# A change to a kernel

A Trainium2 kernel in raw Bass. Each change is traced through the code before it is run; then its result is given, and at the end why.

## The inputs

From the reference program:

~~~python
kernel_name = 'mk_audio_tower_d2_tok_audfeat256_r4_0ecc2e'
~~~

The reference program's inputs, by name, type and shape:

~~~text
x: float32 [8, 4, 750]
L0_tok_conv_w: float32 [9, 4, 4, 3]
L0_tok_conv_b: float32 [9, 4]
L0_tok_bn_gamma: float32 [9, 4]
L0_tok_bn_beta: float32 [9, 4]
L0_tok_bn_mean: float32 [9, 4]
L0_tok_bn_var: float32 [9, 4]
L0_tok_out_w: float32 [64, 4, 1]
L0_tok_out_b: float32 [64]
L0_attn_Q: float32 [8, 32, 64]
L0_attn_K: float32 [8, 32, 64]
L0_attn_VO: float32 [8, 64, 64]
L0_ffn_gate_w: float32 [64, 8]
L0_ffn_gate_b: float32 [8]
L0_ffn_w1: float32 [8, 64, 256]
L0_ffn_b1: float32 [8, 256]
L0_ffn_w2: float32 [8, 256, 64]
L0_ffn_b2: float32 [8, 64]
L1_attn_pos_phases: float32 [4096, 32]
L1_attn_window_deltas: float32 [5]
L1_attn_mc_w: float32 [64, 64]
L1_attn_mc_b: float32 [64]
L1_attn_hop_w1: float32 [96, 64]
L1_attn_hop_b1: float32 [64]
L1_attn_hop_w2: float32 [64, 132]
L1_attn_hop_b2: float32 [132]
L1_attn_cpe_w: float32 [64, 32]
L1_attn_cpe_b: float32 [32]
L1_attn_ve_w: float32 [64, 64]
L1_attn_ve_b: float32 [64]
L1_attn_kce_w: float32 [64, 64]
L1_attn_kce_b: float32 [64]
L1_attn_ksk_w1: float32 [128, 64]
L1_attn_ksk_b1: float32 [64]
L1_attn_ksk_w2: float32 [64, 32]
L1_attn_ksk_b2: float32 [32]
L1_attn_sg_w1: float32 [64, 32]
L1_attn_sg_b1: float32 [32]
L1_attn_sg_w2: float32 [32, 1]
L1_attn_sg_b2: float32 [1]
L1_attn_ln_g: float32 [64]
L1_attn_ln_b: float32 [64]
L1_attn_out_w: float32 [64, 64]
L1_attn_out_b: float32 [64]
L1_ffn_router_w1: float32 [64, 32]
L1_ffn_router_b1: float32 [32]
L1_ffn_router_w2: float32 [32, 6]
L1_ffn_router_b2: float32 [6]
L1_ffn_expert_w1: float32 [6, 64, 64]
L1_ffn_expert_b1: float32 [6, 64]
L1_ffn_expert_w2: float32 [6, 64, 64]
L1_ffn_expert_b2: float32 [6, 64]
L1_ffn_expert_w3: float32 [6, 64, 64]
L1_ffn_expert_b3: float32 [6, 64]
~~~

## The kernel

This version passes the check below. Parts that the changes do not touch are left out, as marked.

~~~python
from contextlib import ExitStack
import concourse.bass as bass
import numpy as np
from concourse import mybir
F32 = mybir.dt.float32
BF16 = mybir.dt.bfloat16
U32 = mybir.dt.uint32
ALU = mybir.AluOpType
ACT = mybir.ActivationFunctionType
AX = mybir.AxisListType.X
B, CIN, L, D = 8, 4, 750, 64
NP, NJ, R = 4, 6, 125
NT, NG = NP * NJ, NP * NJ * 2
HALF = L // 2
NB, KT = 9, 3
NS, SEG = 3, 250
HEADS, QR = 8, 32
E0, F0 = 8, 256
# ... lines 19 to 31 left out
GB, CVB, KSB, GTB, AOB, LNG, LNB, OB, RB2, EB3, WD = (
    0, 8, 264, 392, 394, 658, 722, 786, 850, 856, 1240)
NBIAS = 1245
def build(nc, t, out):
    with ExitStack() as ctx:
        ctx.enter_context(nc.allow_non_contiguous_dma(reason="small weights are laid out on their way in"))
        def sb(name, shape, dt=F32):
            return ctx.enter_context(nc.sbuf_tensor(name, shape, dt))[tuple(slice(None) for _ in shape)]
        psum = ctx.enter_context(nc.psum_tensor("psum", [128, 8, 512], F32))
        bank = [psum[:, i, :] for i in range(8)]
        xbuf = nc.dram_tensor("expert_in", [E0 * ROWS, D], F32, kind="Internal").ap()
        ybuf = nc.dram_tensor("expert_out", [E0 * ROWS, D], F32, kind="Internal").ap()
        H = sb("H", [R, NP, NJ, 2, D])
        XN = sb("XN", [R, NP, NJ, 2, D])
# ... lines 46 to 51 stand in the diff
        zero1 = sb("zero1", [128, 1])
        lnst = sb("lnst", [R, 4, NP, 2 * NJ])
        bias = sb("bias", [128, NBIAS])
# ... lines 55 to 61 left out
        wall = sb("wall", [128, sum(n for _, n in WCOLS)])
        W, at = {}, 0
# ... lines 64 to 66 left out
        qkp = sb("qkp", [128, 2, 2, HEADS * QR])
# ... lines 68 to 74 left out
        def view(at, shape, dt=F32, parts=128):
            n = int(np.prod(shape))
            w = n if dt != BF16 else (n + 1) // 2
            assert at + w <= ASIZE, (at, shape)
            v = arena[0:parts, at:at + w]
            if dt != F32:
                v = v.bitcast(dt)
            if len(shape) > 1:
                dims = [f"d{i}" for i in range(len(shape))]
                v = v.rearrange(f"p ({' '.join(dims)}) -> p {' '.join(dims)}", **dict(zip(dims[1:], shape[1:])))
            return v, at + w
        Fw, at = view(0, [NB * KT, 160], parts=96)
        Wout, at = view(at, [NS * B, D], parts=96)
        P4, at = view(at, [256], parts=4)
        W96, at = view(at, [256], parts=96)
        xc, at = view(at, [SEG], parts=96)
        xs, at = view(at, [SEG], parts=96)
        xr, at = view(at, [SEG], parts=96)
        bmask, at = view(at, [B], parts=96)
        m24, at = view(at, [NS * B], parts=96)
        R4, at = view(at, [96], parts=4)
        bn, at = view(at, [3, NB], parts=96)
        ppt, at = view(at, [NJ * R], parts=PP)
        outb, at = view(at, [D], parts=R)
        phases, at = view(at, [NJ * PP + WN], parts=R)
        ppx, at = view(at, [NJ, PP], parts=R)
        qload, at = view(at, [2, 2, 192])
        voload, at = view(at, [2, 4, D])
        early = [("hop1b", 128), ("kskb", 128), ("kcet", 128), ("kce", 64), ("kb1", 1), ("kceb", 1)]
        wearly, at = view(at, [sum(n for _, n in early)])
        col = 0
# ... lines 106 to 108 left out
        zeros = XN[:, 0].rearrange("r j a d -> r (j a d)")[:, 0:512]
        PAR, OW = NB * CIN * KT, NB * CIN * KT + 5 * NB
# ... lines 111 to 129 stand in the diff
        XSQ, at = view(at, [NJ, D], parts=R)
        lnb, at = view(at, [4, NJ], parts=R)
        LG, at = view(at, [NJ, E0], parts=R)
        LD, at = view(at, [NJ, E0], parts=R)
        EQ, at = view(at, [NJ, E0], parts=R)
        OH, at = view(at, [NJ, E0], parts=R)
        SO, at = view(at, [NJ + 1, E0], parts=R)
        PX, at = view(at, [NJ, E0], parts=R)
        r1, at = view(at, [9, NJ], parts=R)
        w1p, at = view(0, [E0, F0])
        w2e, at = view(at, [E0, 2, D])
        XB, at = view(at, [4, 8, 128], parts=R)
        XBT, at = view(at, [4, ROWS])
        HM, at = view(at, [2, 2, 2, CAP])
        YT, at = view(at, [4, ROWS])
# ... lines 145 to 147 left out
        HG, at = view(0, [2 * L])
        KG, at = view(at, [2 * L])
        SG, at = view(at, [2 * L])
        CX, at = view(at, [2 * L])
        CV, at = view(at, [3 * NJ, 2, 2, D], parts=R)
        TC, at = view(at, [6 * NJ, PH, PP], parts=R)
        TK, at = view(at, [3 * NJ, 2, 2, PP], parts=R)
        SC, at = view(at, [6 * NJ, PH, PP], parts=R)
        SK, at = view(at, [3 * NJ, 2, 2, PP], parts=R)
        QQ = TC.rearrange("r g h p -> r g (h p)")
        FF = SC.rearrange("r g h p -> r g (h p)")
        QF, at = view(at, [8, 2 * R])
        PT, at = view(at, [4, 4, PH, PP], parts=R)
        UV, at = view(at, [2, 4, PP], parts=R)
        UT, at = view(at, [2, 4, PP], parts=R)
        SM, at = view(at, [4, 2, 2, R], parts=R)
        ST, at = view(at, [2, NJ, 2, D])
        WS, at = view(at, [NG * PH], parts=R)
        WA, at = view(at, [3, NG * PH], parts=R)
        WE, at = view(at, [2 * NJ * PH, WN], parts=R)
        WX, at = view(at, [2 * NJ * PH, WN], parts=R)
        GA, at = view(at, [6, NG], parts=R)
        hdl, at = view(at, [WN], parts=R)
        pos1, at = view(at, [L])
        assert at <= ASIZE - 3 * 768, at
        e1w, at = view(0, [2, 3, 128])
        e2w, at = view(at, [3, 128])
        e3w, at = view(at, [3, 128])
        RH, at = view(at, [NP * L])
        H1, at = view(at, [4, HALF])
        H2, at = view(at, [3, NP * L])
        GL, at = view(at, [NG, E1], parts=R)
        GE, at = view(at, [NG, E1], parts=R)
        GO, at = view(at, [NG, E1], parts=R)
        GC, at = view(at, [NG, E1], parts=R)
        GW, at = view(at, [NG, E1], parts=R)
        g1, at = view(at, [8, NG], parts=R)
        YO, at = view(at, [2, 6, D], parts=R)
        YR, at = view(at, [2, D], parts=R)
        assert at <= ASIZE - 3 * 768, at
        S = {}
        def sem(*names):
            for n in names:
                S[n] = ctx.enter_context(nc.semaphore(n))
        sem(*[f"bank_full{i}" for i in range(8)], *[f"bank_free{i}" for i in range(8)])
        sem(*[f"{what}{k}" for k in range(4) for what in ("centred", "squared", "variance", "normed")])
        sem("dve_chain", "act_chain", "pool_chain")
# ... lines 195 to 202 stand in the diff
            "pos", "cx", "hop_act", "tanh", "width", "gate", "warg", "wexp", "wab", "gc", "rg", "sines", "absd",
            "cosines", "prod", "vsum", "uv", "qf_ready", "ff", "state", "h_pre", "lnx",
# ... lines 205 to 215 left out
        def filled(eng, name):
            k = jobs[name]
            eng.wait_ge(full[k % 8], k // 8 + 1)
# ... lines 219 to 233 left out
        def rows(ap, n):
            return ap.unsqueeze(1).to_broadcast([ap.shape[0], n, ap.shape[1]])
# ... lines 236 to 245 left out
        NU = 4 * B
        mx, im, pos, sums, kept, sl, sx, tx, sy = (r1[:, i, :] for i in range(9))
# ... lines 248 to 279 left out
        for b in range(B):
            if b == 1:
                lns += [(1, 3), (1, 3 + NP)]
            if b:
# ... lines 284 to 339 stand in the diff
            prep.append((qload[:, qk, :, 64:128], t[name].rearrange("(g h) r d -> (h r) g d", g=2)))
        for h2 in range(2):
# ... lines 342 to 385 left out
        def _(pe):
# ... lines 387 to 447 left out
                transposes(0, xn_tile, p, S["normed0"])
            for k in range(len(jobs) - 8, len(jobs)):
# ... lines 450 to 480 stand in the diff
                    pe.wait_ge(S["lnb_done"], ln_at[(k_, b + NP if k_ == 1 else b)] + 1)
                    for i in range(3):
                        last = pe.transpose(ps[:, i * R:(i + 1) * R],
                                            XN[:, p, 3 * h + i].rearrange("r a d -> r (a d)"), ident[0:R, 0:R])
# ... lines 485 to 491 stand in the diff
                                         W["gw"][:, E0 * a:E0 * a + E0], start=True, stop=True)
                elif kind == "pos":
# ... lines 494 to 498 left out
                else:
                    _, b, j, h = job
# ... lines 501 to 563 stand in the diff
            pe.wait_ge(S["xb_loaded"], 16 * 8)
            for e in range(4):
# ... lines 566 to 611 left out
            def hidden(p):
                for h in range(2):
                    emptied(pe, ("xt", 1, p, h))
                for th in range(2):
                    cols = slice(p * L + th * HALF, p * L + (th + 1) * HALF)
# ... lines 617 to 625 left out
            def tokens(p, h):
# ... lines 627 to 630 left out
                for i in range(NJ * p + 3 * h, NJ * p + 3 * h + 3):
                    cols = slice(i * R, (i + 1) * R)
# ... lines 633 to 718 left out
            for p in range(NP):
                emptied(pe, ("xt", 3, p, 0))
                emptied(pe, ("xt", 3, p, 1))
                for th in range(2):
                    cols = slice(p * L + th * HALF, p * L + (th + 1) * HALF)
# ... lines 724 to 766 left out
        def _(sp):
# ... lines 768 to 775 left out
            sp.dma_start(P4[:, OW:OW + D], t["L0_tok_out_w"].rearrange("v c o -> c (v o)")).then_inc(S["dma_conv"], 16)
            sp.dma_start(outb[:, :], t["L0_tok_out_b"].partition_broadcast(R)).then_inc(S["dma_conv"], 16)
            sp.wait_ge(S["zeroed"], 1)
# ... lines 779 to 781 left out
            sp.wait_ge(S["zeroed"], 2)
            for dst, src in prep:
                sp.dma_start(dst, src).then_inc(S["dma_prep"], 16)
# ... lines 785 to 808 stand in the diff
            sp.dma_start(w2e.rearrange("f e h d -> f (e h) d"),
                         t["L0_ffn_w2"].rearrange("e (h f) d -> f (e h) d", h=2)).then_inc(S["w_late"], 16)
            sp.wait_ge(S["scattered"], 16 * NG)
# ... lines 812 to 839 left out
        def _(pool):
            n_ = [0]
            def link(ins):
                n_[0] += 1
                ins.then_inc(S["pool_chain"], 1)
                pool.wait_ge(S["pool_chain"], n_[0])
# ... lines 846 to 870 left out
            pool.memset(qload, 0.0)
# ... lines 872 to 877 stand in the diff
            pool.wait_ge(S["bn_var"], 1)
            pool.tensor_tensor(bn[:, 1, :], bn[:, 0, :], mhalf[0:96, 0:NB], ALU.pow).then_inc(S["bn_rstd"], 1)
            pool.wait_ge(S["vo_ready"], 1)
# ... lines 881 to 884 left out
            ins.then_inc(S["vo_ready"], 1)
            def scale(k, p):
                pool.wait_ge(S[f"variance{k}"], p + 1)
# ... lines 888 to 897 stand in the diff
                pool.memset(XN[:, p, :, :, D - 1:D], 1.0).then_inc(S["v_ready"], 1)
            link(pool.memset(SO[:, NJ, :], 0.0))
            for p in range(2):
                for h in range(2):
                    pool.wait_ge(full[jobs[("xt", 0, p, h)] % 8], jobs[("xt", 0, p, h)] // 8 + 1)
# ... lines 903 to 927 stand in the diff
                elif kind == "ln_mean":
# ... lines 929 to 952 left out
                elif kind == "slots":
# ... lines 954 to 966 left out
                    if b == 0:
                        pool.wait_ge(S["xbuf_zero"], 16 * E0)
                elif kind == "scatter":
                    _, b, j = job
                    p, a = b % NP, b // NP
                    g = b * NJ + j
                    pool.indirect_dma_start(out=xbuf, out_offset=bass.IndirectOffsetOnAxis(ap=slot_in[:, g:g + 1],
                                                                                           axis=0),
# ... lines 975 to 981 stand in the diff
            pool.memset(big[:, 1:2], -1.0e4).then_inc(S["big"], 1)
            pool.memset(YT[:, :, CAP:ROWS], 0.0).then_inc(S["big"], 1)
            pool.wait_ge(S["y_stored"], 16 * 8)
            def gather(p, js=range(NJ)):
                for j in js:
                    for a in range(2):
                        g = a * NT + p * NJ + j
                        pool.indirect_dma_start(
                            out=XN[:, p, j, a, :], out_offset=None, in_=ybuf,
                            in_offset=bass.IndirectOffsetOnAxis(ap=slot_out[:, g:g + 1], axis=0),
                            bounds_check=E0 * ROWS - 1, oob_is_err=False).then_inc(gathered[p], 16)
# ... lines 993 to 1056 left out
        def _(act):
            for i in range(NB):
# ... lines 1059 to 1061 left out
                act.activation(xr, ps[0:96, 0:SEG], ACT.Relu, bias=W96[:, PAR + i:PAR + i + 1]).then_inc(done, 1)
                if i == 4:
                    for qk in range(2):
# ... lines 1065 to 1073 stand in the diff
                    act.activation(W["kcet"][0:64, 64:128], ps[0:64, 0:64], ACT.Copy).then_inc(done, 1)
                    ps2, done2 = filled(act, "kb")
                    act.activation(W["kb"], ps2[:, 0:1], ACT.Identity, bias=W["kb1"]).then_inc(done2, 1)
# ... lines 1077 to 1106 left out
                       .then_inc(done, 1)
            squares(0, 0, xn_flat(0))
# ... lines 1109 to 1157 stand in the diff
                k = jobs[name]
                act.activation(dst, ps[0:dst.shape[0], 0:dst.shape[1]], ACT.Copy).then_inc(done, 1)
            for e in range(4):
                copy_out(("xbt", e, 0), XBT[:, e, 0:4 * R])
            for kind, e in ffn_order:
                if kind == "h1":
                    for a in range(2):
                        for nn in range(2):
                            name = ("h1", e, a, 0, nn)
                            ps, done = filled(act, name)
                            act.activation(HM[:, e % 2, a, 0, nn * CH:(nn + 1) * CH], ps[:, 0:CH], ACT.Relu,
                                           bias=W["b1"][:, 2 * (e + 4 * a):2 * (e + 4 * a) + 1]).then_inc(done, 1)
                elif kind == "y":
                    for nn in range(2):
                        ps, done = filled(act, ("y", e, nn))
                        act.activation(YT[:, e, nn * CH:(nn + 1) * CH], ps[:, 0:CH], ACT.Identity,
                                       bias=W["b2"][:, e:e + 1]).then_inc(done, 1)
# ... lines 1175 to 1256 left out
            for p in range(NP):
                for th in range(2):
                    name = ("rh", p, th)
                    ps, done = filled(act, name)
                    act.activation(RH[0:64, p * L + th * HALF:p * L + (th + 1) * HALF], ps[0:64, 0:HALF], ACT.Relu,
                                   bias=W["rb1"][0:64, :]).then_inc(done, 1)
# ... lines 1263 to 1268 left out
            def hidden_out(layer, x):
                a, p, th, ep = units1[x]
                name = (f"l{layer}", x)
                dst = H1[:, x % 4, :] if layer == 1 else H2[:, ep, p * L + th * HALF:p * L + (th + 1) * HALF]
# ... lines 1273 to 1281 left out
        def _(dve):
            n_ = [0]
            def link(ins):
                n_[0] += 1
                ins.then_inc(S["dve_chain"], 1)
                dve.wait_ge(S["dve_chain"], n_[0])
# ... lines 1288 to 1354 left out
            dve.wait_ge(S["xbuf_zero"], 16 * E0)
            for p in range(2):
                centre(0, p, pairs(H, p), pairs(XN, p))
# ... lines 1358 to 1400 stand in the diff
                    link(dve.tensor_tensor(EQ, LG, over(mx, NJ, E0), ALU.is_equal))
                    link(dve.tensor_tensor(EQ, EQ, rows(iota8, NJ), ALU.mult))
                    link(dve.tensor_reduce(im, EQ, AX, ALU.min))
                    dve.tensor_tensor(OH, rows(iota8, NJ), over(im, NJ, E0), ALU.is_equal).then_inc(S["onehot"], 1)
# ... lines 1405 to 1411 stand in the diff
                    dve.reciprocal(prob[:, NJ * b:NJ * b + NJ], sums).then_inc(S["pos_ready"], 1)
                elif job[0] == "ln_mean":
# ... lines 1414 to 1416 left out
                    dve.reduce_sum(lnb[:, 0, :], H[:, b % NP, :, b // NP, :], AX).then_inc(S["lnb_sum"], 1)
                elif job[0] == "ln_std":
                    dve.wait_ge(S["lnb_x"], ln_at[job[1:3]] + 1)
                    dve.reduce_sum(lnb[:, 2, :], XSQ, AX).then_inc(S["lnb_ssq"], 1)
                elif job[0] == "out":
                    _, b, j, h = job
                    p, a = b % NP, b // NP
# ... lines 1424 to 1432 stand in the diff
            def copy_out(name, dst):
                ps, done = filled(dve, name)
                k = jobs[name]
                dve.tensor_copy(dst, ps[0:dst.shape[0], 0:dst.shape[1]]).then_inc(done, 1)
# ... lines 1437 to 1463 left out
            def running_mean(p):
                for h in range(2):
                    emptied(dve, ("xt", 1, p, h))
                cols, own = slice(p * L, (p + 1) * L), slice(p % 2 * L, p % 2 * L + L)
# ... lines 1468 to 1686 left out
~~~

## The check

Each version is built for the chip and then run in the instruction-level simulator with its race detector on. The run must end, and the outputs must be finite and agree with the reference within bounds. A version can fail by a data race, a semaphore race, a deadlock, NaN or inf, wrong values, a read of memory that it has not written, or a refusal by the build. The simulator fills memory that was never written with NaN and refuses most reads of bytes that still belong to an earlier tile. The race detector takes semaphore waits and drains, with what follows from them, as order. Queue order serves between TensorE's matmuls and transposes, except in the row-tile case below; on another engine it does not order a compute instruction's write after an earlier compute instruction's read, whatever the distance. It also counts as data races, when nothing orders them, two engines on one PSUM bank and 32-partition quadrant, reads included; two matmuls from different row tiles of one tiling mode into one bank and quadrant; and two Pool instructions in which different Q7 cores both read or both write the same 16 partitions, the cores being counted from each operand's start partition. A wait on an engine's compute instruction covers its earlier compute instructions. Most reads of SBUF or PSUM bytes last written under another tensor's name are refused, padding included.

## Change 1, to the kernel above

~~~diff
--- before.py
+++ after.py
@@ -46,6 +46,7 @@
         XT = sb("XT", [128, NP * L])
         ident = sb("ident", [128, 128])
         identb = sb("identb", [128, 128], BF16)
+        onesb = sb("onesb", [128, 128], BF16)
         triu = sb("triu", [128, 128])
         ones = sb("ones", [128, 128])
         mhalf = sb("mhalf", [128, 64])
@@ -111,19 +112,16 @@
         SQ, at_sq = view(ASIZE - 3 * 768, [3, 768], parts=R)
         assert at <= ASIZE - 3 * 768
         PPF = sb("PPF", [128, L])
-        QA, at = view(0, [2, HEADS, L], BF16)
-        QB, at = view(at, [2, HEADS, L], BF16)
-        KA, at = view(at, [2, HEADS, L], BF16)
-        KB, at = view(at, [2, HEADS, L], BF16)
-        SP, at = view(at, [2, 3, L], BF16)
-        RR, at = view(at, [2, HALF])
+        QH, at = view(0, [2, 2, L])
+        KH, at = view(at, [2, 2, L])
+        NS_, at = view(at, [2, HALF + 1], BF16)
         CT, at = view(at, [2, 4, L])
-        PR, at = view(at, [4, L], parts=R)
-        MX, at = view(at, [2, 24], parts=R)
-        M1, at = view(at, [2, 12], parts=R)
-        MR, at = view(at, [2, 12], parts=R)
-        NM, at = view(at, [2, 36], BF16, parts=R)
-        MT, at = view(at, [2, 126], BF16, parts=36)
+        PR, at = view(at, [4, 2, HALF], parts=R)
+        MX, at = view(at, [2, 2, 6], parts=R)
+        M1, at = view(at, [2, 6], parts=R)
+        MR, at = view(at, [2, 6], parts=R)
+        NM, at = view(at, [2, 18], BF16, parts=R)
+        MT, at = view(at, [2, 126], BF16, parts=18)
         RD, at = view(at, [2, 4], parts=R)
         OT, at = view(at, [8, D], parts=R)
         OR, at = view(at, [D], parts=R)
@@ -195,8 +193,8 @@
         sem("zeroed", "dma_conv", "dma_weights", "consts", "w96", "conv_w", "bn_var", "bn_rstd",
             "conv_x", "vo_ready", "xbuf_zero",
             "ppt", "ppf", "trig_r", "trig_done")
-        sem("ring_full", "ring_free", "split1", "resid", "split2", "split3", "qk_dma0", "qk_dma1", "kb_ones", "v_ready",
-            "mx_half", "mx_neg", "shift_in", "shift_out", "shift_dma", "st_done", "exp_done", "pv_done", "ctx_out",
+        sem("ring_full", "ring_free0", "ring_free1", "ring_free2", "v_ready", "mx_ready", "shift_in", "shift_dma0", "shift_dma1",
+            "st_done", "exp_done", "pv_done", "ctx_out",
             "att_h", "lnb_sum", "lnb_x", "lnb_ssq", "lnb_done", "onehot_sum", "pos_ready", "memory", "big_set", "dma_prep")
         sem("late_zero", "w_late", "big", "route_ld", "route_ex", "onehot", "slots", "scattered", "xb_loaded",
             "y_stored", "gathered0", "gathered1", "gathered2", "gathered3",
@@ -284,56 +282,66 @@
                 lns.append((2, b - 1))
         lns.append((2, B - 1))
         ln_at = {x: k for k, x in enumerate(lns)}
-        def ring_jobs(n, c):
+        NQ = 8 * B
+        def place(m):
+            b, u = divmod(m, 8)
+            return b, u // 2, u % 2
+        def maxima(m, c):
+            return [("score", m + 2, 2 * c + h2) for h2 in range(2)] if m + 2 < NQ else []
+        def ring_jobs(m, c):
+            b, hp, th = place(m)
+            s = 12 * hp + 6 * th + c
             found = []
-            if n + 2 < NU:
-                found += [("score", n + 2, 4 * c + i) for i in range(4)]
-            if c == 1 and n + 1 < NU:
-                found.append(("shift", n + 1))
-            b, hp = divmod(n, 4)
-            if hp < 2 and b + 1 < B and c >= 2:
-                found.append(("proj", b + 1, hp, (c - 2) // 2, c % 2))
-            k = 6 * hp + c - 2
-            if b > 0 and 0 <= k < 12:
-                found.append(("out", b - 1, k // 2, k % 2))
-            if b < 2 and hp == 2 and c < 2:
-                found.append(("xt", 1, b + 2, c))
-            if b > 0 and hp == 3:
-                found += {0: [("xt", 2, b - 1, 0)], 1: [("xt", 2, b - 1, 1)], 2: [("logits", b - 1)],
-                          4: [("pos", b - 1)]}.get(c, [])
+            if c == 1 and 2 <= m + 1 < NQ:
+                found.append(("shift", m + 1))
+            if b == 0 and s in (2, 3, 4, 5):
+                found.append(("proj", 0, 1, (s - 2) // 2, s % 2))
+            if b + 1 < B and s in (14, 16, 18, 20):
+                found.append(("proj", b + 1, 0, (s - 14) // 4, (s - 14) // 2 % 2))
+            if b + 1 < B and s in (26, 28, 30, 32):
+                found.append(("proj", b + 1, 1, (s - 26) // 4, (s - 26) // 2 % 2))
+            if b > 0 and 3 <= s < 27 and s % 2 == 1:
+                found.append(("out", b - 1, (s - 3) // 4, (s - 3) // 2 % 2))
+            if b < 2 and s in (24, 27):
+                found.append(("xt", 1, b + 2, (s - 24) // 3))
+            if b > 0:
+                found += {35: [("xt", 2, b - 1, 0)], 36: [("xt", 2, b - 1, 1)], 38: [("logits", b - 1)],
+                          42: [("pos", b - 1)]}.get(s, [])
             return found
-        def side_jobs(n, c):
-            b, hp = divmod(n, 4)
+        def side_jobs(m, c):
+            b, hp, th = place(m)
+            s = 12 * hp + 6 * th + c
             found = []
-            if b < 2 and hp < 2 and c in (2, 4):
-                found.append(("ln_mean" if c == 2 else "ln_std", 1, b + 2 + NP * hp))
+            if b < 2 and s in (4, 8, 15, 19):
+                found.append(("ln_mean" if s in (4, 15) else "ln_std", 1, b + 2 + NP * (s >= 15)))
             if b > 0:
-                if hp == 2 and c in (3, 4):
-                    found.append(("ln_mean" if c == 3 else "ln_std", 2, b - 1))
-                if hp == 3 and c in (2, 3):
-                    found.append(("choose" if c == 2 else "weigh", b - 1))
-            if b > 1:
-                if hp == 0 and c == 2:
-                    found.append(("slots", b - 2))
-                if hp < 2 and c >= 3:
-                    found.append(("scatter", b - 2, 3 * hp + c - 3))
+                if s in (28, 32):
+                    found.append(("ln_mean" if s == 28 else "ln_std", 2, b - 1))
+                if s == 39:
+                    found += [("choose", b - 1), ("weigh", b - 1)]
+                if s == 44:
+                    found.append(("slots", b - 1))
+                if s >= 45:
+                    found += [("scatter", b - 1, 2 * (s - 45)), ("scatter", b - 1, 2 * (s - 45) + 1)]
             return found
         before = [("proj", 0, 0, qk, th) for qk in range(2) for th in range(2)]
-        before += [("score", 0, i) for i in range(24)] + [("shift", 0)]
-        before += [("proj", 0, 1, qk, th) for qk in range(2) for th in range(2)]
-        before += [("score", 1, i) for i in range(24)]
+        for q in range(2):
+            before += [("score", q, i) for i in range(12)] + [("shift", q)]
         b = B - 1
-        after = [("slots", b - 1)] + [("scatter", b - 1, j) for j in range(NJ)]
-        after += [("out", b, j, h) for j in range(NJ) for h in range(2)]
+        after = [("out", b, j, h) for j in range(NJ) for h in range(2)]
         after += [("ln_mean", 2, b), ("ln_std", 2, b), ("xt", 2, b, 0), ("xt", 2, b, 1), ("logits", b), ("choose", b),
                   ("weigh", b), ("pos", b), ("slots", b)] + [("scatter", b, j) for j in range(NJ)]
-        order = before + [x for n in range(NU) for c in range(6) for x in ring_jobs(n, c) + side_jobs(n, c)] + after
+        order = before + [x for m in range(NQ) for c in range(6)
+                          for x in maxima(m, c) + ring_jobs(m, c) + side_jobs(m, c)] + after
         on_ring = ("proj", "score", "shift", "out", "xt", "logits", "pos")
         ring_at = {x: k for k, x in enumerate(y for y in order if y[0] in on_ring)}
-        nproj = {x: k for k, x in enumerate(y for y in order if y[0] == "proj")}
-        ring_bank = [bank[0], bank[1]]
-        st_bank = [[bank[2], bank[3]], [bank[4], bank[5]]]
-        ctx_bank = [bank[6], bank[7]]
+        ring_bank = [bank[0], bank[1], bank[2]]
+        ring_free = [S["ring_free0"], S["ring_free1"], S["ring_free2"]]
+        st_bank = [[bank[3], bank[4]], [bank[5], bank[6]]]
+        ctx_bank = bank[7]
+        def ring_emptied(eng, job):
+            k = ring_at[job]
+            eng.wait_ge(ring_free[k % 3], k // 3 + 1)
         wd = []
         prep = []
         for qk, name in enumerate(("L0_attn_Q", "L0_attn_K")):
@@ -450,31 +458,35 @@
                 pe.wait_ge(free[k % 8], k // 8 + 1)
             def ring(job):
                 k = ring_at[job]
-                if k >= 2:
-                    pe.wait_ge(S["ring_free"], k - 1)
-                ps = ring_bank[k % 2]
+                if k >= 3:
+                    pe.wait_ge(ring_free[k % 3], k // 3)
+                ps = ring_bank[k % 3]
                 kind = job[0]
                 if kind == "proj":
                     _, b, g, qk, th = job
                     p, a = b % NP, b // NP
                     if ("xt", 1, b, 1) in ring_at:
-                        pe.wait_ge(S["ring_free"], ring_at[("xt", 1, b, 1)] + 1)
+                        ring_emptied(pe, ("xt", 1, b, 0))
+                        ring_emptied(pe, ("xt", 1, b, 1))
                     last = pe.matmul(ps[:, 0:HALF], qkp[:, a, qk, g * 128:(g + 1) * 128],
                                      XT[:, p * L + th * HALF:p * L + (th + 1) * HALF], start=True, stop=True)
                 elif kind == "score":
-                    _, n, i = job
-                    b, hp = divmod(n, 4)
-                    h2, j, half = i // 12, i // 2 % 6, i % 2
-                    if i == 0:
-                        pe.wait_ge(S["qk_dma0"] if hp < 2 else S["qk_dma1"], 16 * 12 * (b + 1))
-                    h = 2 * hp + h2
-                    last = pe.matmul(ps[0:R, 0:HALF], QA[0:96, b % 2, h, j * R:(j + 1) * R],
-                                     KA[0:96, b % 2, h, half * HALF:(half + 1) * HALF], start=True, stop=True)
+                    _, q, i = job
+                    b, hp, th = place(q)
+                    h2, half, j = i % 2, i // 2 % 2, 3 * th + i // 4
+                    g, row = hp // 2, 64 * (hp % 2) + 32 * h2
+                    if i == 0 and q % 4 == 0:
+                        for qk in range(2):
+                            for part in range(2):
+                                ring_emptied(pe, ("proj", b, g, qk, part))
+                    last = pe.matmul(ps[0:R, 0:HALF], QH[row:row + 32, b % 2, g, j * R:(j + 1) * R],
+                                     KH[row:row + 32, b % 2, g, half * HALF:(half + 1) * HALF],
+                                     start=True, stop=True, tile_position=(row, 0))
                 elif kind == "shift":
-                    n = job[1]
-                    pe.wait_ge(S["shift_in"], n + 1)
-                    last = pe.transpose(ps[0:36, 0:63].bitcast(BF16)[:, 0:R],
-                                        NM[:, n % 2, :], identb[0:R, 0:R])
+                    q = job[1]
+                    pe.wait_ge(S["shift_in"], q + 1)
+                    last = pe.transpose(ps[0:18, 0:63].bitcast(BF16)[:, 0:R],
+                                        NM[:, q % 2, :], identb[0:R, 0:R])
                 elif kind == "xt":
                     _, k_, b, h = job
                     p = b % NP
@@ -485,7 +497,10 @@
                 elif kind == "logits":
                     b = job[1]
                     p, a = b % NP, b // NP
-                    pe.wait_ge(S["ring_free"], ring_at[("xt", 2, b, 1)] + 1)
+                    if b == 0:
+                        pe.wait_ge(S["dma_weights"], 16 * len(wd))
+                    ring_emptied(pe, ("xt", 2, b, 0))
+                    ring_emptied(pe, ("xt", 2, b, 1))
                     for j in range(NJ):
                         c = p * L + j * R
                         last = pe.matmul(ps[0:R, E0 * j:E0 * j + E0], XT[:, c:c + R],
@@ -501,63 +516,60 @@
                     for i in range(2):
                         hp = 2 * h + i
                         if j == 0 and i == 0:
-                            pe.wait_ge(S["ctx_out"], 2 * (4 * b + 2 * h + 2))
+                            pe.wait_ge(S["ctx_out"], 8 * b + 4 * h + 4)
                         last = pe.matmul(ps[0:R, i * 130:(i + 1) * 130], CT[:, b % 2, hp, j * R:(j + 1) * R],
                                          vox[:, hp, :], start=True, stop=True)
                 last.then_inc(S["ring_full"], 1)
-            def scores_t(n, c, h2, th):
-                b, hp = divmod(n, 4)
-                x = 12 * n + 2 * c + h2
-                if th == 0:
-                    if x >= 2:
-                        pe.wait_ge(S["exp_done"], x - 1)
-                    if c == 0 and h2 == 0:
-                        pe.wait_ge(S["shift_dma"], 48 * (n + 1))
-                        if n == 0:
-                            pe.wait_ge(S["kb_ones"], 2)
-                h = 2 * hp + h2
-                cols = slice(th * HALF, (th + 1) * HALF)
-                ps = st_bank[h2][th][0:R, 0:HALF]
-                pe.matmul(ps, KA[0:96, b % 2, h, c * R:(c + 1) * R], QA[0:96, b % 2, h, cols],
-                          start=True, stop=False)
-                last = pe.matmul(ps, KB[0:99, b % 2, h, c * R:(c + 1) * R], QB[0:99, b % 2, h, cols],
-                                 start=False, stop=True)
-                if th == 1:
+            def scores_t(m, c, h2):
+                b, hp, th = place(m)
+                x = 6 * m + c
+                g, row = hp // 2, 64 * (hp % 2) + 32 * h2
+                if h2 == 0 and x >= 2:
+                    pe.wait_ge(S["exp_done"], x - 1)
+                pe.matmul(st_bank[x % 2][h2][0:R, 0:HALF], KH[row:row + 32, b % 2, g, c * R:(c + 1) * R],
+                          QH[row:row + 32, b % 2, g, th * HALF:(th + 1) * HALF],
+                          start=True, stop=False, tile_position=(row, 0))
+            def shifts(m, c, h2):
+                b, hp, th = place(m)
+                x = 6 * m + c
+                row = 64 * (hp % 2) + 32 * h2
+                if c == 0 and h2 == 0:
+                    pe.wait_ge((S["shift_dma0"], S["shift_dma1"])[m % 2], 32 * (m // 2 + 1))
+                last = pe.matmul(st_bank[x % 2][h2][0:R, 0:HALF], onesb[row:row + 3, 0:R],
+                                 NS_[row:row + 3, th, 0:HALF], start=False, stop=True, tile_position=(row, 0))
+                if h2 == 1:
                     last.then_inc(S["st_done"], 1)
-            def values(n, c, th):
-                b = n // 4
+            def values(x):
+                m, c = divmod(x, 6)
+                b = m // 8
                 p, a = b % NP, b // NP
-                if th == 0:
-                    pe.wait_ge(S["exp_done"], 12 * n + 2 * c + 2)
-                    if c == 0:
-                        pe.wait_ge(S["v_ready"], p + 1)
-                if c == 0 and n:
-                    pe.wait_ge(S["ctx_out"], 2 * n - 1 + th)
+                pe.wait_ge(S["exp_done"], x + 1)
+                if c == 0:
+                    pe.wait_ge(S["v_ready"], p + 1)
+                    if m:
+                        pe.wait_ge(S["ctx_out"], m)
                 for h2 in range(2):
-                    last = pe.matmul(ctx_bank[th][64 * h2:64 * h2 + 64, 0:HALF], XN[:, p, c, a, :],
-                                     PR[:, (2 * c + h2) % 4, th * HALF:(th + 1) * HALF],
+                    last = pe.matmul(ctx_bank[64 * h2:64 * h2 + 64, 0:HALF], XN[:, p, c, a, :],
+                                     PR[:, x % 4, h2, :],
                                      start=(c == 0), stop=(c == 5), tile_position=(0, 64 * h2))
-                if th == 1:
-                    last.then_inc(S["pv_done"], 1)
+                last.then_inc(S["pv_done"], 1)
             for job in before:
                 ring(job)
-            for n in range(NU):
+            for m in range(NQ):
                 for c in range(6):
-                    js = ring_jobs(n, c)
-                    rest = [(1, scores_t, (n, c, h2, th)) for h2 in range(2) for th in range(2)]
-                    u = 6 * n + c - 1
-                    if u >= 0:
-                        rest += [(2, values, (u // 6, u % 6, th)) for th in range(2)]
-                    total, spent, m = sum(x[0] for x in rest), 0, 0
-                    for k_, (share, emit, what) in enumerate(rest):
-                        emit(*what)
-                        if k_ in (1, 3, 4) and m < len(js):
-                            ring(js[m])
-                            m += 1
-                    for job in js[m:]:
+                    x = 6 * m + c
+                    mx = maxima(m, c)
+                    for h2 in range(2):
+                        scores_t(m, c, h2)
+                    for job in mx:
                         ring(job)
-            values(NU - 1, 5, 0)
-            values(NU - 1, 5, 1)
+                    for h2 in range(2):
+                        shifts(m, c, h2)
+                    if x:
+                        values(x - 1)
+                    for job in ring_jobs(m, c):
+                        ring(job)
+            values(6 * NQ - 1)
             for job in after:
                 if job in ring_at:
                     ring(job)
@@ -785,24 +797,15 @@
             for dst, src in wd:
                 sp.dma_start(dst, src).then_inc(S["dma_weights"], 16)
             for job in order:
-                if job[0] == "proj" and job[4] == 1:
-                    _, b, g, qk, th = job
-                    dma = S["qk_dma0"] if g == 0 else S["qk_dma1"]
-                    sp.wait_ge(S["split3"], nproj[job] + 1)
-                    if b >= 2:
-                        sp.wait_ge(S["st_done"], 48 * (b - 1))
-                    for arr, terms in (((QA, (0, 0, 1)), (QB, (0, 2, 1))), ((KA, (0, 1, 0)), (KB, (2, 0, 1))))[qk]:
-                        for s, term in enumerate(terms):
-                            sp.dma_start(arr[32 * s:32 * s + 32, b % 2, 4 * g:4 * g + 4, :],
-                                         SP[:, qk, term, :]).then_inc(dma, 16)
                 if job[0] == "shift":
-                    n = job[1]
-                    b, hp = divmod(n, 4)
-                    sp.wait_ge(S["ring_free"], ring_at[job] + 1)
-                    for term in range(3):
-                        dst = QB[96 + term:97 + term, b % 2, 2 * hp:2 * hp + 2, :]
-                        sp.dma_start(dst.rearrange("o h (j r) -> o (h j) r", r=R), MT[12 * term:12 * term + 12, n % 2, 0:R])\
-                            .then_inc(S["shift_dma"], 16)
+                    q = job[1]
+                    b, hp, th = place(q)
+                    ring_emptied(sp, job)
+                    for h2 in range(2):
+                        row = 64 * (hp % 2) + 32 * h2
+                        sp.dma_start(NS_[row:row + 3, th, 0:HALF].rearrange("t (j r) -> t j r", r=R),
+                                     MT[9 * h2:9 * h2 + 9, q % 2, 0:R])\
+                            .then_inc((S["shift_dma0"], S["shift_dma1"])[q % 2], 16)
             sp.wait_ge(S["late_zero"], 1)
             sp.dma_start(w1p[0:64, 0:4, :], t["L0_ffn_w1"][0:4].rearrange("e d f -> d e f")).then_inc(S["w_late"], 16)
             sp.dma_start(w1p[64:128, 4:8, :], t["L0_ffn_w1"][4:8].rearrange("e d f -> d e f")).then_inc(S["w_late"], 16)
@@ -872,6 +875,7 @@
             pool.memset(wall[:, :], 0.0)
             pool.memset(vox[:, :, :], 0.0).then_inc(S["zeroed"], 1)
             pool.wait_ge(S["consts"], 2)
+            pool.memset(onesb[:, :], 1.0)
             pool.tensor_copy(identb[:, :], ident[:, :]).then_inc(S["consts"], 1)
             pool.iota(out=iota8[:, :], pattern=[[1, E0]], base=-E0, channel_multiplier=0,
                       allow_small_or_imprecise_dtypes=True).then_inc(S["consts"], 1)
@@ -888,10 +892,6 @@
                 link(pool.tensor_tensor(lnst[:, 3, p, :], lnst[:, 2, p, :], mhalf[0:R, 0:2 * NJ], ALU.pow))
                 pool.tensor_tensor(pairs(XN, p), pairs(XN, p), over(lnst[:, 3, p, :], 2 * NJ, D), ALU.mult)\
                     .then_inc(S[f"normed{k}"], 1)
-            pool.wait_ge(S["vo_ready"], 2)
-            for a in range(2):
-                pool.memset(KB[96:99, a], 1.0).then_inc(S["kb_ones"], 1)
-                pool.wait_ge(S["kb_ones"], a + 1)
             scale(0, 0)
             scale(0, 1)
             def values_ready(p):
@@ -903,25 +903,18 @@
                 values_ready(p)
             for job in order:
                 kind = job[0]
-                if kind == "proj":
-                    _, b, g, qk, th = job
-                    q = nproj[job]
-                    cols = slice(th * HALF, (th + 1) * HALF)
-                    pool.wait_ge(S["ring_free"], ring_at[job] + 1)
-                    link(pool.tensor_copy(SP[:, qk, 1, cols], RR[:, q % 2, :]))
-                    pool.tensor_tensor(SP[:, qk, 2, cols], RR[:, q % 2, :], SP[:, qk, 1, cols], ALU.subtract)\
-                        .then_inc(S["split3"], 1)
-                elif kind == "score" and job[2] == 23:
-                    n = job[1]
-                    pool.wait_ge(S["mx_neg"], n + 1)
-                    if n >= 2:
-                        pool.wait_ge(S["ring_full"], ring_at[("shift", n - 2)] + 1)
-                    m, nm = M1[:, n % 2, :], NM[:, n % 2, :]
-                    link(pool.tensor_scalar(nm[:, 0:12], m, -1.0, None, ALU.mult))
-                    link(pool.tensor_tensor(MR[:, 0, :], m, nm[:, 0:12], ALU.add))
-                    link(pool.tensor_scalar(nm[:, 12:24], MR[:, 0, :], -1.0, None, ALU.mult))
-                    link(pool.tensor_tensor(MR[:, 1, :], MR[:, 0, :], nm[:, 12:24], ALU.add))
-                    pool.tensor_scalar(nm[:, 24:36], MR[:, 1, :], -1.0, None, ALU.mult).then_inc(S["shift_in"], 1)
+                if kind == "score" and job[2] == 11:
+                    q = job[1]
+                    pool.wait_ge(S["mx_ready"], q + 1)
+                    if q >= 2:
+                        pool.wait_ge(S["ring_full"], ring_at[("shift", q - 2)] + 1)
+                    nm = NM[:, q % 2, :].rearrange("r (h t j) -> r h t j", h=2, t=3)
+                    m_, ra, rb = (v.rearrange("r (h j) -> r h j", h=2) for v in (M1[:, q % 2], MR[:, 0, :], MR[:, 1, :]))
+                    link(pool.tensor_scalar(nm[:, :, 0, :], m_, -1.0, None, ALU.mult))
+                    link(pool.tensor_tensor(ra, m_, nm[:, :, 0, :], ALU.add))
+                    link(pool.tensor_scalar(nm[:, :, 1, :], ra, -1.0, None, ALU.mult))
+                    link(pool.tensor_tensor(rb, ra, nm[:, :, 1, :], ALU.add))
+                    pool.tensor_scalar(nm[:, :, 2, :], rb, -1.0, None, ALU.mult).then_inc(S["shift_in"], 1)
                 elif kind == "xt" and job[1] == 1 and job[3] == 1:
                     pool.wait_ge(S["ring_full"], ring_at[job] + 1)
                     values_ready(job[2])
@@ -975,7 +968,7 @@
                                             in_=XN[:, p, j, a, :], in_offset=None, bounds_check=E0 * ROWS - 1,
                                             oob_is_err=False).then_inc(S["scattered"], 16)
                 if job == after[NJ]:
-                    pool.wait_ge(S["st_done"], 12 * NU)
+                    pool.wait_ge(S["st_done"], 6 * NQ)
                     pool.memset(w1p, 0.0).then_inc(S["late_zero"], 1)
                     pool.wait_ge(S["late_zero"], 1)
             pool.memset(big[:, 0:1], 1.0e4)
@@ -1065,9 +1058,7 @@
                         for a in range(2):
                             ps, done = filled(act, ("qkp", qk, a))
                             act.wait_ge(S["zeroed"], 2)
-                            act.activation(qkp[:, a, qk, :].rearrange("p (g r h) -> p g h r", g=2, h=4),
-                                           ps[:, 0:256].rearrange("p (g h r) -> p g h r", g=2, h=4), ACT.Copy)\
-                               .then_inc(done, 1)
+                            act.activation(qkp[:, a, qk, :], ps[:, 0:256], ACT.Copy).then_inc(done, 1)
                 if i == 5:
                     ps, done = filled(act, "kcet")
                     act.activation(W["kcet"][0:64, 0:64], ps[0:64, 0:64], ACT.Copy)
@@ -1109,49 +1100,44 @@
             squares(0, 1, xn_flat(1))
             to_xt(0, 0)
             to_xt(0, 1)
-            def split1(job):
+            def projected(job):
                 _, b, g, qk, th = job
                 k = ring_at[job]
                 act.wait_ge(S["ring_full"], k + 1)
-                group = 2 * b + g
-                if group and qk == 0 and th == 0:
-                    prev = group - 1
-                    act.wait_ge((S["qk_dma0"], S["qk_dma1"])[prev % 2], 16 * 12 * (prev // 2 + 1))
-                act.activation(SP[:, qk, 0, th * HALF:(th + 1) * HALF], ring_bank[k % 2][:, 0:HALF], ACT.Copy,
-                               scale=(0.125 if qk == 0 else 1.0)).then_inc(S["split1"], 1)
-            def exp_(n, c, h2):
-                x = 12 * n + 2 * c + h2
+                act.activation((QH if qk == 0 else KH)[:, b % 2, g, th * HALF:(th + 1) * HALF],
+                               ring_bank[k % 3][:, 0:HALF], ACT.Copy,
+                               scale=(0.125 if qk == 0 else 1.0)).then_inc(ring_free[k % 3], 1)
+            def exp_(m, c):
+                x = 6 * m + c
                 act.wait_ge(S["st_done"], x + 1)
                 if x >= 4:
-                    act.wait_ge(S["pv_done"], x // 2 - 1)
-                act.activation(PR[:, x % 4, :].rearrange("r (h c) -> r h c", h=2),
-                               psum[0:R, 2 + 2 * h2:4 + 2 * h2, 0:HALF], ACT.Exp).then_inc(S["exp_done"], 1)
-            def ctx_out(n):
-                b, hp = divmod(n, 4)
-                act.wait_ge(S["pv_done"], 6 * (n + 1))
+                    act.wait_ge(S["pv_done"], x - 3)
+                act.activation(PR[:, x % 4], psum[0:R, 3 + 2 * (x % 2):5 + 2 * (x % 2), 0:HALF], ACT.Exp)\
+                   .then_inc(S["exp_done"], 1)
+            def ctx_out(m):
+                b, hp, th = place(m)
+                act.wait_ge(S["pv_done"], 6 * (m + 1))
                 if b >= 2:
                     act.wait_ge(S["ring_full"], ring_at[("out", b - 2, NJ - 1, 1)] + 1)
-                for th in range(2):
-                    act.activation(CT[:, b % 2, hp, th * HALF:(th + 1) * HALF], ctx_bank[th][:, 0:HALF], ACT.Copy)\
-                       .then_inc(S["ctx_out"], 1)
+                act.activation(CT[:, b % 2, hp, th * HALF:(th + 1) * HALF], ctx_bank[:, 0:HALF], ACT.Copy)\
+                   .then_inc(S["ctx_out"], 1)
             def weigh(b):
                 act.wait_ge(S["route_ld"], b + 1)
                 act.activation(LD, LD, ACT.Exp).then_inc(S["route_ex"], 1)
             for job in before:
                 if job[0] == "proj":
-                    split1(job)
-            for n in range(NU):
+                    projected(job)
+            for m in range(NQ):
                 for c in range(6):
-                    exp_(n, c, 0)
-                    exp_(n, c, 1)
-                    if c == 0 and n:
-                        ctx_out(n - 1)
-                    for job in ring_jobs(n, c) + side_jobs(n, c):
+                    exp_(m, c)
+                    if c == 0 and m:
+                        ctx_out(m - 1)
+                    for job in ring_jobs(m, c) + side_jobs(m, c):
                         if job[0] == "proj":
-                            split1(job)
+                            projected(job)
                         elif job[0] == "weigh":
                             weigh(job[1])
-            ctx_out(NU - 1)
+            ctx_out(NQ - 1)
             weigh(B - 1)
             def copy_out(name, dst):
                 ps, done = filled(act, name)
@@ -1358,43 +1344,36 @@
             for p in range(2):
                 variance(0, p)
             for job in order:
-                if job in ring_at:
+                if job in ring_at and job[0] != "proj":
                     k = ring_at[job]
-                    ps = ring_bank[k % 2]
+                    ps, done = ring_bank[k % 3], ring_free[k % 3]
                     dve.wait_ge(S["ring_full"], k + 1)
                 if job[0] == "score":
-                    _, n, i = job
-                    dve.reduce_max(MX[:, n % 2, i:i + 1], ps[0:R, 0:HALF], AX).then_inc(S["ring_free"], 1)
-                    if i == 23:
-                        dve.wait_ge(S["ring_free"], k + 1)
-                        if n >= 2:
-                            dve.wait_ge(S["shift_in"], n - 1)
-                        dve.reduce_max(M1[:, n % 2, :], MX[:, n % 2, :].rearrange("r (t h) -> r t h", h=2), AX)\
-                           .then_inc(S["mx_neg"], 1)
-                elif job[0] == "proj":
-                    _, b, g, qk, th = job
-                    q = nproj[job]
-                    dve.wait_ge(S["split1"], q + 1)
+                    _, q, i = job
+                    if i == 0 and q >= 2:
+                        dve.wait_ge(S["shift_in"], q - 1)
+                    col = 3 * (i % 2) + i // 4
+                    dve.reduce_max(MX[:, q % 2, i // 2 % 2, col:col + 1], ps[0:R, 0:HALF], AX).then_inc(done, 1)
+                    if i == 11:
+                        for i in (9, 10, 11):
+                            ring_emptied(dve, ("score", q, i))
+                        dve.tensor_tensor(M1[:, q % 2], MX[:, q % 2, 0, :], MX[:, q % 2, 1, :], ALU.max)\
+                           .then_inc(S["mx_ready"], 1)
+                elif job[0] == "shift":
+                    q = job[1]
                     if q >= 2:
-                        dve.wait_ge(S["split3"], q - 1)
-                    dve.scalar_tensor_tensor(RR[:, q % 2, :], ps[:, 0:HALF], 0.125 if qk == 0 else 1.0,
-                                             SP[:, qk, 0, th * HALF:(th + 1) * HALF], ALU.mult, ALU.subtract)\
-                       .then_inc(S["ring_free"], 1)
-                elif job[0] == "shift":
-                    n = job[1]
-                    if n >= 2:
-                        dve.wait_ge(S["shift_dma"], 48 * (n - 1))
-                    dve.tensor_copy(MT[:, n % 2, 0:R], ps[0:36, 0:63].bitcast(BF16)[:, 0:R]).then_inc(S["ring_free"], 1)
+                        dve.wait_ge((S["shift_dma0"], S["shift_dma1"])[q % 2], 32 * (q // 2))
+                    dve.tensor_copy(MT[:, q % 2, 0:R], ps[0:18, 0:63].bitcast(BF16)[:, 0:R]).then_inc(done, 1)
                 elif job[0] == "xt":
                     _, which, b, h = job
                     p, a = b % NP, b // NP
                     r = slice(0, 128) if which == 1 else slice(64 * a, 64 * a + 64)
                     dve.tensor_copy(XT[r, p * L + h * HALF:p * L + (h + 1) * HALF], ps[r, 0:HALF])\
-                       .then_inc(S["ring_free"], 1)
+                       .then_inc(done, 1)
                 elif job[0] == "logits":
                     dve.tensor_tensor(LG, ps[0:R, 0:NJ * E0].rearrange("r (g e) -> r g e", e=E0),
-                                      rows(bias[0:R, GB:GB + E0], NJ), ALU.add).then_inc(S["ring_free"], 1)
-                    dve.wait_ge(S["ring_free"], k + 1)
+                                      rows(bias[0:R, GB:GB + E0], NJ), ALU.add).then_inc(done, 1)
+                    ring_emptied(dve, job)
                 elif job[0] == "choose":
                     link(dve.reduce_max(mx, LG, AX))
                     dve.tensor_tensor(LD, LG, over(mx, NJ, E0), ALU.subtract).then_inc(S["route_ld"], 1)
@@ -1405,7 +1384,7 @@
                 elif job[0] == "pos":
                     b = job[1]
                     link(dve.tensor_tensor(PX, ps[0:R, 0:NJ * E0].rearrange("r (g e) -> r g e", e=E0), OH, ALU.mult))
-                    dve.sem_inc(S["ring_free"], 1)
+                    dve.sem_inc(done, 1)
                     dve.wait_ge(S["route_ex"], b + 1)
                     dve.reduce_sum(pos, PX, AX)
                     link(dve.reduce_sum(sums, LD, AX))
@@ -1424,9 +1403,9 @@
                     v = ps[0:R, 0:260].rearrange("r (h c) -> r h c", c=D + 1)
                     link(dve.reciprocal(RD[:, h, :].unsqueeze(2), v[:, :, D:D + 1]))
                     dve.tensor_tensor(OT[:, 4 * h:4 * h + 4, :], v[:, :, 0:D], over(RD[:, h, :], 4, D), ALU.mult)\
-                       .then_inc(S["ring_free"], 1)
+                       .then_inc(done, 1)
                     if h == 1:
-                        dve.wait_ge(S["ring_free"], k + 1)
+                        ring_emptied(dve, job)
                         link(dve.reduce_sum(OR, OT.rearrange("r h d -> r d h"), AX))
                         dve.tensor_tensor(H[:, p, j, a, :], H[:, p, j, a, :], OR, ALU.add).then_inc(S["att_h"], 1)
             dve.wait_ge(S["att_h"], NJ * B)
~~~

### Trace

1. Hunks in order.
- New SBUF tile `onesb`.
- Arena: QA/QB/KA/KB/SP/RR give way to fp32 `QH`, `KH`, bf16 `NS_`; PR, MX, M1, MR, NM, MT are reshaped.
- Semaphores: `ring_free` becomes three, `shift_dma` two, `mx_ready` is new; split, qk_dma and kb_ones go.
- Schedule: `NQ` = 32 units; ring banks 0-2, score banks 3-6, ctx bank 7.
- PE: ring of 3; K=32 score matmuls with `tile_position=(row, 0)`; `scores_t`, `shifts`, `values`; a `dma_weights` wait.
- SP: two shift DMAs per unit, MT to NS_.
- Pool: `onesb` memset, KB ones and proj split removed, new NM layout.
- ACT: plain qkp copy, `projected`, `exp_`, `ctx_out`.
- DVE: per-bank `done`, MX/M1, MT copy.

2. Space. The attention region starts at 0 and drops from 4 x 6000 words (QA to KB) to 2 x 3000 words plus 376; `onesb` adds 256 bytes per partition. The attention region shrinks.

3. Ring order. `ring_at` numbers jobs as `maxima + ring_jobs + side_jobs`; PE emits `mx` and then `ring_jobs(m, c)`, the same sequence. `before` has 4 proj (k=0-3), scores 4-15, shift 16, scores 17-28, shift 29. Job k waits `ring_free[k%3] >= k//3`, and each job has exactly one freeing increment, from ACT for proj and DVE otherwise. Each increment follows `ring_full >= k+1`, which follows the previous free of that bank, so the counts are unambiguous. Ring matmuls from different rows into one bank are separated by that free wait.

4. Row tiles in the score banks. `st_bank[x%2][h2]` is written by `scores_t` and `shifts`, both at `row = 64*(hp%2) + 32*h2`: the same row tile. Across x and x+2 the row can change (m=1 to m=2, row 0 to 64). `exp_done >= x-1` stands before h2=0 and orders both heads after exp x-2, which followed `st_done`. The two heads use banks 3/4 or 5/6, never the same one. No conflict arises.

5. Accumulation. `start=True` in `scores_t` clears its own bank; the `mx` jobs in between write banks 0-2; `shifts` adds with `start=False`. In `values`, h2=0 and h2=1 write partitions 0-63 and 64-127 of bank 7, different quadrants. At c=0, `ctx_out >= m` orders the restart after the ACT copy of unit m-1. `exp_` x waits `pv_done >= x-3`, meaning values(x-4) has finished with `PR[:, x%4]`.

6. Who writes `onesb` before PE reads it? The memset stands on Pool just before the `identb` copy that increments `consts`, and a wait covers earlier instructions. Any PE wait on `consts` is left out. The printed chain gives order: Pool increments `shift_in` later, and PE waits on it at shift 0, before the first `shifts`. The memset writes 128 partitions from partition 0, and the `identb` copy touches another tensor.

7. NS_ overwrite. The DMA for shift q writes rows `row:row+3`, column half th, which unit q-4 last read. SP waits `ring_emptied(shift q)`, which follows the DVE copy, which follows the PE transpose issued at (q-1, c=1), after all `shifts` of q-4. That orders it. `shifts` waits `shift_dma[m%2] >= 32*(m//2+1)`: 32 for m=0 and m=1, 64 for m=2, 512 for m=31. The next DMA pair on that semaphore (q=m+2) follows the transpose at (m+1, 1), after this wait. The DVE wait `32*(q//2)` precedes its own copy, which gates the pair. No semaphore race.

8. Shift layout. NM columns are (h t j), 18 in all. After the transpose, MT partition 9*h2+3t+j holds 125 values. The destination `t j r` is 3x3x125 and the source `[9, 125]`, equal in count and order. Query tile j of half th is `3*th + i//4`, and `col = 3*(i%2) + i//4` matches `r h j`. M1 is the max over both key halves. The shapes 9-partition to 3-partition resemble the old 12-to-1 form; the builder's matching rule is not printed.

9. MX and M1. The write at i=0 waits `shift_in >= q-1`, which follows Pool's reads of M1(q-2), which followed `mx_ready`. At i=11, waits on scores 9, 10 and 11 cover the DVE writes. `for i in (9, 10, 11)` rebinds i harmlessly.

10. QH/KH overwrite. The old SP wait `st_done >= 48*(b-1)` is gone. `projected` waits `ring_full >= k+1`, a PE completion later in PE order than every read of batch b-2. Proj b+1 is issued during batch b, so buffer (b+1)%2 was last read in batch b-1. The read side: score q=8(b+1) first comes at s=36, after g=0 proj at s=14-20; g=1 at s=26-32 is waited at q%4==0. For b=0, g=1 proj at s=2-5 precedes q=4 at s=12. `scores_t` follows those waits in PE order.

11. Arena aliasing. QH at words 0-3000 and KH at 3000-6000 overlay Fw, Wout and part of P4. The first ACT write follows proj 0 on PE, after the conv and `transposes(0, ...)`. The removed `vo_ready >= 2` wait guarded the KB memset only. PR now starts at 12376; CT starts at 6376 and runs over qload, voload and wearly. Their readers are the prologue jobs: PE waits for all last banks to be freed, and `kb1` is read by ACT earlier. The readers of `hop1b` and `kskb` in `wearly` lie in lines left out.

12. Values. `qkp` is now copied in (g h r) order, so partition 32*h+r matches `row`: head 4g+2(hp%2)+h2 = 2hp+h2. The scale 0.125 is kept. The fp32 scores and the bf16 shift share one group in fp32 PSUM. The "out" wait `8b+4h+4` counts the ctx copies of hp 2h and 2h+1 in both halves. "out" for b-1 starts at s=3; ctx_out(8b-1) is issued by ACT at c=0. No cycle.

13. Side jobs. "out" ends at s=25, ln 2 at s=28 and 32, xt at 35-36, logits 38, choose 39, pos 42, slots 44, scatters 45-47 cover j=0-5. For b<2, ln_mean/std of b+2 at s=4/8 and b+2+NP at 15/19 keep the `lns` order, ahead of xt 1 at s=24/27. Proj b+1 with `("xt", 1, b+1, ·)`: for b+1=2, xt came in batch 0. Does xt 2 (b-1) at s=35 overwrite XT rows a proj still needs? Proj reads all 128 rows of pair p with zero-padded weights, at s<=32, and the DVE copy follows a later ring_full. `st_done >= 6*NQ` = 192 equals the increment total. The scatter of b-1 reads XN after its slots job; the ln bodies are left out.

14. Legality. `tile_position` rows 0/32/64/96 equal the operands' start partitions, as the Trainium skill, "TensorE: Matmul & The Clock Gate", requires. The K=3 shift matmul at row 96 and the K=32 score matmul share the 32-row tile. The bf16 transpose of 125 columns pairs the last with zero inside the 63 words. `after[NJ]` is still an "out" job.

15. Weighing. No printed line gives a certain fault. The riskiest new accesses are the row-tiled writes into banks 3-6, closed by `pe.wait_ge(S["exp_done"], x - 1)`, and the NS_ rewrite, closed by `ring_emptied(sp, job)`. The remaining risk is a race in side jobs or arena overlays whose lines are left out. The forecast is a pass.

Verdict before the run: it passes the check (chance of passing: 62 in 100).

### Result

The version passed the check. It also gave the right result on a Trainium2 chip.

## Why change 1 passed

A near version failed with a data race:

~~~text
RaceCondition: Single-core race (core 0)
READ(wall) without proper synchronization with prior op WRITE(wall) that updates dma_weights to 16, but this READ only waited on dma_weights >= 0. The prior op is SDMA packets on HWDGE queue of SP (qSPDynamicHW) engines 0,1,2,3,4,5,6,7,8,9,10,11,12,13,14,15 (#37 on engine 0).
Prior Instruction I-7816 :  SP DMACopy out=[dt.float32@wall_set:[[1348, 64], [1, 8]]] in=[dt.float32@in_L0_ffn_gate_w_set:[[8, 64], [1, 8]]] queue=qSPDynamicHW mode=Copy oob_is_err=True cce_op=AluOpType.bypass single_packet=False ant_dge_precooked=False  update:S[dma_weights]+=16
[cut]
~~~

From that version to this one:

~~~diff
--- before.py
+++ after.py
@@ -498,4 +498,6 @@
                     b = job[1]
                     p, a = b % NP, b // NP
+                    if b == 0:
+                        pe.wait_ge(S["dma_weights"], 16 * len(wd))
                     ring_emptied(pe, ("xt", 2, b, 0))
                     ring_emptied(pe, ("xt", 2, b, 1))
~~~

The riskiest place was the first read of the gate weights in `wall`. SP loads them with `for dst, src in wd: sp.dma_start(dst, src).then_inc(S["dma_weights"], 16)`. In the kernel before the change, SP issued the projection copies behind those loads, and PE waited on `qk_dma0` and `qk_dma1`. That likely stood in for the order; no message names it. The change removes those copies and waits, so the "logits" matmul, which reads `W["gw"]`, needs its own wait.

The line that supplies it is `pe.wait_ge(S["dma_weights"], 16 * len(wd))` under `if b == 0`. The value is the full count, so no partial arrival can meet it, and the later batches follow on PE behind it.

The near version lacks exactly these two lines. Its message names a READ of `wall` that waited only on `dma_weights >= 0`, against I-7816, the SP copy of `in_L0_ffn_gate_w_set`. The reader is cut from the message and is likely the "logits" matmul.

The rule comes from the message and agrees with the Trainium skill, "DMA: Bandwidth & Descriptors": data has landed only once the DMA's full semaphore increment has arrived, and completion is not first-in first-out per issuing engine. The later `shift_dma` waits on the same queue do not prove that the weights have landed: those copies, of 9 and 3 partitions, use fewer engines than the 16 in the message.

The trace in hindsight. The forecast was right, but the trace missed the place the near version exposes: step 1 lists the `dma_weights` wait and no step tests it. Step 10 names only `st_done` as lost with the SP block, not the `qk_dma` waits. Steps 3, 4 and 7 close real risks.

Steps 1 and 13 miscount: `NQ = 8 * B` is 64, not 32, so `6*NQ` is 384, not 192; it still equals the increment total. In step 7, 512 is right for m=31, but the last unit is m=63, which waits for 1024. Step 14 is false in "still": `after[NJ]` was the job `("scatter", b - 1, 5)` before the change and becomes an "out" job with it.

Steps 6, 11 and 13 rested on left-out lines, and step 8 on a builder rule that is not printed. The result settles the `[9, 125]` to 3x3x125 DMA, the arena overlays and the side jobs for this run.

To carry over. When a change removes DMAs together with the waits on them, list every earlier load on that queue and find, for each first reader, a wait on that load's own semaphore at its full count.
